# Twice as many chunks with row fetches on the sync queue, a resized row ring, and a shifted order of work in the closing pairs

A Trainium2 kernel in Tile, reviewed for correctness before it was run.

## The reference

~~~python
import numpy as np
import jax
import jax.numpy as jnp
def _softmax(x, axis=-1):
    return jax.nn.softmax(x, axis=axis)
def _gelu(x):
    return jax.nn.gelu(x, approximate=True)
def _silu(x):
    return jax.nn.silu(x)
def _sigmoid(x):
    return jax.nn.sigmoid(x)
def _layernorm(x, axis=-1, eps=1e-5):
    m = jnp.mean(x, axis=axis, keepdims=True)
    v = jnp.var(x, axis=axis, keepdims=True)
    return (x - m) / jnp.sqrt(v + eps)
def _scatter_add(tgt, idx, src, axis=0):
    return tgt.at[idx].add(src)
def _segment_sum(src, seg, n):
    return jax.ops.segment_sum(src, seg, n)
kernel_name = 'mk_rec_standalone_d1_rec_7086f9'
def setup_inputs(seed: int = 0):
    np.random.seed(seed)
    _w = jnp.asarray
    def _rec_inputs():
        import jax
        import jax.numpy as jnp
        _rk = jax.random.key(seed)
        r_batch_user = jnp.stack([jax.random.randint(jax.random.fold_in(jax.random.fold_in(_rk, 1), 0), (16384,), 18, 99999, jnp.int32), jax.random.randint(jax.random.fold_in(jax.random.fold_in(_rk, 1), 1), (16384,), 0, 99995, jnp.int32), jax.random.randint(jax.random.fold_in(jax.random.fold_in(_rk, 1), 2), (16384,), 0, 99985, jnp.int32), jax.random.randint(jax.random.fold_in(jax.random.fold_in(_rk, 1), 3), (16384,), 4, 99995, jnp.int32), jax.random.randint(jax.random.fold_in(jax.random.fold_in(_rk, 1), 4), (16384,), 6, 99990, jnp.int32), jax.random.randint(jax.random.fold_in(jax.random.fold_in(_rk, 1), 5), (16384,), 6, 100000, jnp.int32), jax.random.randint(jax.random.fold_in(jax.random.fold_in(_rk, 1), 6), (16384,), 12, 99990, jnp.int32), jax.random.randint(jax.random.fold_in(jax.random.fold_in(_rk, 1), 7), (16384,), 2, 99999, jnp.int32), jax.random.randint(jax.random.fold_in(jax.random.fold_in(_rk, 1), 8), (16384,), 1, 99986, jnp.int32), jax.random.randint(jax.random.fold_in(jax.random.fold_in(_rk, 1), 9), (16384,), 14, 99993, jnp.int32), jax.random.randint(jax.random.fold_in(jax.random.fold_in(_rk, 1), 10), (16384,), 13, 99999, jnp.int32), jax.random.randint(jax.random.fold_in(jax.random.fold_in(_rk, 1), 11), (16384,), 5, 99957, jnp.int32), jax.random.randint(jax.random.fold_in(jax.random.fold_in(_rk, 1), 12), (16384,), 1, 100001, jnp.int32), jax.random.randint(jax.random.fold_in(jax.random.fold_in(_rk, 1), 13), (16384,), 12, 99995, jnp.int32), jax.random.randint(jax.random.fold_in(jax.random.fold_in(_rk, 1), 14), (16384,), 13, 100001, jnp.int32), jax.random.randint(jax.random.fold_in(jax.random.fold_in(_rk, 1), 15), (16384,), 30, 99998, jnp.int32), jax.random.randint(jax.random.fold_in(jax.random.fold_in(_rk, 1), 16), (16384,), 18, 100001, jnp.int32), jax.random.randint(jax.random.fold_in(jax.random.fold_in(_rk, 1), 17), (16384,), 12, 100000, jnp.int32), jax.random.randint(jax.random.fold_in(jax.random.fold_in(_rk, 1), 18), (16384,), 1, 99997, jnp.int32), jax.random.randint(jax.random.fold_in(jax.random.fold_in(_rk, 1), 19), (16384,), 8, 100001, jnp.int32), jax.random.randint(jax.random.fold_in(jax.random.fold_in(_rk, 1), 20), (16384,), 12, 100000, jnp.int32), jax.random.randint(jax.random.fold_in(jax.random.fold_in(_rk, 1), 21), (16384,), 37, 99995, jnp.int32), jax.random.randint(jax.random.fold_in(jax.random.fold_in(_rk, 1), 22), (16384,), 7, 99989, jnp.int32), jax.random.randint(jax.random.fold_in(jax.random.fold_in(_rk, 1), 23), (16384,), 0, 100000, jnp.int32), jax.random.randint(jax.random.fold_in(jax.random.fold_in(_rk, 1), 24), (16384,), 9, 99998, jnp.int32), jax.random.randint(jax.random.fold_in(jax.random.fold_in(_rk, 1), 25), (16384,), 6, 99989, jnp.int32), jax.random.randint(jax.random.fold_in(jax.random.fold_in(_rk, 1), 26), (16384,), 5, 99998, jnp.int32), jax.random.randint(jax.random.fold_in(jax.random.fold_in(_rk, 1), 27), (16384,), 5, 99996, jnp.int32), jax.random.randint(jax.random.fold_in(jax.random.fold_in(_rk, 1), 28), (16384,), 6, 99984, jnp.int32), jax.random.randint(jax.random.fold_in(jax.random.fold_in(_rk, 1), 29), (16384,), 19, 99963, jnp.int32), jax.random.randint(jax.random.fold_in(jax.random.fold_in(_rk, 1), 30), (16384,), 3, 99967, jnp.int32), jax.random.randint(jax.random.fold_in(jax.random.fold_in(_rk, 1), 31), (16384,), 44, 99980, jnp.int32), jax.random.randint(jax.random.fold_in(jax.random.fold_in(_rk, 1), 32), (16384,), 6, 99998, jnp.int32), jax.random.randint(jax.random.fold_in(jax.random.fold_in(_rk, 1), 33), (16384,), 29, 99988, jnp.int32), jax.random.randint(jax.random.fold_in(jax.random.fold_in(_rk, 1), 34), (16384,), 52, 99996, jnp.int32), jax.random.randint(jax.random.fold_in(jax.random.fold_in(_rk, 1), 35), (16384,), 27, 100001, jnp.int32), jax.random.randint(jax.random.fold_in(jax.random.fold_in(_rk, 1), 36), (16384,), 0, 99997, jnp.int32), jax.random.randint(jax.random.fold_in(jax.random.fold_in(_rk, 1), 37), (16384,), 7, 99980, jnp.int32), jax.random.randint(jax.random.fold_in(jax.random.fold_in(_rk, 1), 38), (16384,), 9, 99998, jnp.int32), jax.random.randint(jax.random.fold_in(jax.random.fold_in(_rk, 1), 39), (16384,), 21, 99998, jnp.int32), jax.random.randint(jax.random.fold_in(jax.random.fold_in(_rk, 1), 40), (16384,), 0, 99994, jnp.int32), jax.random.randint(jax.random.fold_in(jax.random.fold_in(_rk, 1), 41), (16384,), 3, 99997, jnp.int32), jax.random.randint(jax.random.fold_in(jax.random.fold_in(_rk, 1), 42), (16384,), 8, 99991, jnp.int32), jax.random.randint(jax.random.fold_in(jax.random.fold_in(_rk, 1), 43), (16384,), 19, 99987, jnp.int32), jax.random.randint(jax.random.fold_in(jax.random.fold_in(_rk, 1), 44), (16384,), 20, 99994, jnp.int32), jax.random.randint(jax.random.fold_in(jax.random.fold_in(_rk, 1), 45), (16384,), 22, 99981, jnp.int32), jax.random.randint(jax.random.fold_in(jax.random.fold_in(_rk, 1), 46), (16384,), 12, 99991, jnp.int32), jax.random.randint(jax.random.fold_in(jax.random.fold_in(_rk, 1), 47), (16384,), 4, 99984, jnp.int32), jax.random.randint(jax.random.fold_in(jax.random.fold_in(_rk, 1), 48), (16384,), 20, 99995, jnp.int32), jax.random.randint(jax.random.fold_in(jax.random.fold_in(_rk, 1), 49), (16384,), 22, 100001, jnp.int32), jax.random.randint(jax.random.fold_in(jax.random.fold_in(_rk, 1), 50), (16384,), 2, 99996, jnp.int32), jax.random.randint(jax.random.fold_in(jax.random.fold_in(_rk, 1), 51), (16384,), 14, 99985, jnp.int32), jax.random.randint(jax.random.fold_in(jax.random.fold_in(_rk, 1), 52), (16384,), 4, 99996, jnp.int32), jax.random.randint(jax.random.fold_in(jax.random.fold_in(_rk, 1), 53), (16384,), 9, 99978, jnp.int32), jax.random.randint(jax.random.fold_in(jax.random.fold_in(_rk, 1), 54), (16384,), 7, 99994, jnp.int32), jax.random.randint(jax.random.fold_in(jax.random.fold_in(_rk, 1), 55), (16384,), 20, 99984, jnp.int32), jax.random.randint(jax.random.fold_in(jax.random.fold_in(_rk, 1), 56), (16384,), 23, 99994, jnp.int32), jax.random.randint(jax.random.fold_in(jax.random.fold_in(_rk, 1), 57), (16384,), 6, 99993, jnp.int32), jax.random.randint(jax.random.fold_in(jax.random.fold_in(_rk, 1), 58), (16384,), 22, 99991, jnp.int32), jax.random.randint(jax.random.fold_in(jax.random.fold_in(_rk, 1), 59), (16384,), 3, 99995, jnp.int32), jax.random.randint(jax.random.fold_in(jax.random.fold_in(_rk, 1), 60), (16384,), 9, 99988, jnp.int32), jax.random.randint(jax.random.fold_in(jax.random.fold_in(_rk, 1), 61), (16384,), 4, 99991, jnp.int32), jax.random.randint(jax.random.fold_in(jax.random.fold_in(_rk, 1), 62), (16384,), 13, 99992, jnp.int32), jax.random.randint(jax.random.fold_in(jax.random.fold_in(_rk, 1), 63), (16384,), 17, 99981, jnp.int32), jax.random.randint(jax.random.fold_in(jax.random.fold_in(_rk, 1), 64), (16384,), 5, 99997, jnp.int32), jax.random.randint(jax.random.fold_in(jax.random.fold_in(_rk, 1), 65), (16384,), 12, 99990, jnp.int32), jax.random.randint(jax.random.fold_in(jax.random.fold_in(_rk, 1), 66), (16384,), 46, 99984, jnp.int32), jax.random.randint(jax.random.fold_in(jax.random.fold_in(_rk, 1), 67), (16384,), 9, 99960, jnp.int32), jax.random.randint(jax.random.fold_in(jax.random.fold_in(_rk, 1), 68), (16384,), 26, 99988, jnp.int32)], axis=1)
        r_batch_label = jax.random.randint(jax.random.fold_in(_rk, 2), (16384, 1), 1, 99989, jnp.int32)
        return r_batch_user, r_batch_label
    r_batch_user, r_batch_label = _rec_inputs()
    def _L0_rec_setup():
        import jax, jax.numpy as jnp
        import numpy as np
        ITEM_NUM = 100000
        E = 96
        FG = [20, 20, 10, 10, 2, 2, 2, 1, 1, 1]
        F = sum(FG)
        G = len(FG)
        B = 8192
        EPS_DICE = 1e-09
        EPS_BN = 1e-05
        def _bn_eval(x, eps):
            return x * (1.0 / np.sqrt(1.0 + eps))
        def _dice(x, alpha, eps):
            p = jax.nn.sigmoid(_bn_eval(x, eps))
            return (alpha * (1.0 - p) + p) * x
        def _forward(batch_user, batch_label, emb, W1, b1, a1, W2, b2, W3, b3, Wf1, bf1, af1, Wf2, bf2, af2, Wf3, bf3, window):
            u = emb[batch_user]
            ql = emb[batch_label[:, 0]]
            q = jnp.broadcast_to(ql[:, None, :], u.shape)
            z = jnp.concatenate([q, u, q - u, q * u], axis=-1)
            h = _dice(z @ W1 + b1, a1, EPS_DICE)
            h = h @ W2 + b2
            att = h @ W3 + b3
            eff = (batch_user < ITEM_NUM)[..., None]
            pre = jnp.where(eff, u * att, 0.0)
            pooled = jnp.einsum('gf,bfe->bge', window, pre).reshape(u.shape[0], G * E)
            x = jnp.concatenate([pooled, ql], axis=-1)
            h = _dice(_bn_eval(x @ Wf1 + bf1, EPS_BN), af1, EPS_DICE)
            h = _dice(_bn_eval(h @ Wf2 + bf2, EPS_BN), af2, EPS_DICE)
            return h @ Wf3 + bf3
        key = jax.random.key(seed)
        k = jax.random.split(key, 16)
        def xav(kk, shape):
            return jax.random.normal(kk, shape, jnp.float32) * np.sqrt(2.0 / (shape[0] + shape[1]))
        emb = jax.random.normal(k[0], (ITEM_NUM + 1, E), jnp.float32) * 0.0001
        W1 = xav(k[1], (4 * E, 64))
        b1 = jnp.zeros((64,), jnp.float32)
        a1 = jax.random.uniform(k[2], (64,), jnp.float32)
        W2 = xav(k[3], (64, 16))
        b2 = jnp.zeros((16,), jnp.float32)
        W3 = xav(k[4], (16, 1))
        b3 = jnp.zeros((1,), jnp.float32)
        Wf1 = xav(k[5], ((G + 1) * E, 200))
        bf1 = jnp.zeros((200,), jnp.float32)
        af1 = jax.random.uniform(k[6], (200,), jnp.float32)
        Wf2 = xav(k[7], (200, 80))
        bf2 = jnp.zeros((80,), jnp.float32)
        af2 = jax.random.uniform(k[8], (80,), jnp.float32)
        Wf3 = xav(k[9], (80, 1))
        bf3 = jnp.zeros((1,), jnp.float32)
        wm = np.zeros((G, F), np.float32)
        s = 0
        for i, f in enumerate(FG):
            wm[i, s:s + f] = 1.0
            s += f
        window = jnp.asarray(wm)
        batch_user = jax.random.randint(k[10], (B, F), 0, ITEM_NUM + 1)
        batch_label = jax.random.randint(k[11], (B, 1), 0, ITEM_NUM)
        return dict(batch_user=batch_user, batch_label=batch_label, emb=emb, W1=W1, b1=b1, a1=a1, W2=W2, b2=b2, W3=W3, b3=b3, Wf1=Wf1, bf1=bf1, af1=af1, Wf2=Wf2, bf2=bf2, af2=af2, Wf3=Wf3, bf3=bf3, window=window)
    _L0_rec_all = _L0_rec_setup()
    _L0_rec_in = {k: v for k, v in _L0_rec_all.items() if k in ('emb', 'W1', 'b1', 'a1', 'W2', 'b2', 'W3', 'b3', 'Wf1', 'bf1', 'af1', 'Wf2', 'bf2', 'af2', 'Wf3', 'bf3', 'window', )}
    del _L0_rec_all
    return {
        "r_batch_user": r_batch_user,
        "r_batch_label": r_batch_label,
        "L0_rec_emb": _L0_rec_in["emb"],
        "L0_rec_W1": _L0_rec_in["W1"],
        "L0_rec_b1": _L0_rec_in["b1"],
        "L0_rec_a1": _L0_rec_in["a1"],
        "L0_rec_W2": _L0_rec_in["W2"],
        "L0_rec_b2": _L0_rec_in["b2"],
        "L0_rec_W3": _L0_rec_in["W3"],
        "L0_rec_b3": _L0_rec_in["b3"],
        "L0_rec_Wf1": _L0_rec_in["Wf1"],
        "L0_rec_bf1": _L0_rec_in["bf1"],
        "L0_rec_af1": _L0_rec_in["af1"],
        "L0_rec_Wf2": _L0_rec_in["Wf2"],
        "L0_rec_bf2": _L0_rec_in["bf2"],
        "L0_rec_af2": _L0_rec_in["af2"],
        "L0_rec_Wf3": _L0_rec_in["Wf3"],
        "L0_rec_bf3": _L0_rec_in["bf3"],
        "L0_rec_window": _L0_rec_in["window"],
    }
def reference(r_batch_user, r_batch_label, L0_rec_emb, L0_rec_W1, L0_rec_b1, L0_rec_a1, L0_rec_W2, L0_rec_b2, L0_rec_W3, L0_rec_b3, L0_rec_Wf1, L0_rec_bf1, L0_rec_af1, L0_rec_Wf2, L0_rec_bf2, L0_rec_af2, L0_rec_Wf3, L0_rec_bf3, L0_rec_window):
    import jax
    import jax.numpy as jnp
    def _L0_rec_ref(batch_user, batch_label, emb, W1, b1, a1, W2, b2, W3, b3, Wf1, bf1, af1, Wf2, bf2, af2, Wf3, bf3, window):
        import jax, jax.numpy as jnp
        import numpy as np
        ITEM_NUM = 100000
        E = 96
        FG = [20, 20, 10, 10, 2, 2, 2, 1, 1, 1]
        F = sum(FG)
        G = len(FG)
        B = 8192
        EPS_DICE = 1e-09
        EPS_BN = 1e-05
        def _bn_eval(x, eps):
            return x * (1.0 / np.sqrt(1.0 + eps))
        def _dice(x, alpha, eps):
            p = jax.nn.sigmoid(_bn_eval(x, eps))
            return (alpha * (1.0 - p) + p) * x
        def _forward(batch_user, batch_label, emb, W1, b1, a1, W2, b2, W3, b3, Wf1, bf1, af1, Wf2, bf2, af2, Wf3, bf3, window):
            u = emb[batch_user]
            ql = emb[batch_label[:, 0]]
            q = jnp.broadcast_to(ql[:, None, :], u.shape)
            z = jnp.concatenate([q, u, q - u, q * u], axis=-1)
            h = _dice(z @ W1 + b1, a1, EPS_DICE)
            h = h @ W2 + b2
            att = h @ W3 + b3
            eff = (batch_user < ITEM_NUM)[..., None]
            pre = jnp.where(eff, u * att, 0.0)
            pooled = jnp.einsum('gf,bfe->bge', window, pre).reshape(u.shape[0], G * E)
            x = jnp.concatenate([pooled, ql], axis=-1)
            h = _dice(_bn_eval(x @ Wf1 + bf1, EPS_BN), af1, EPS_DICE)
            h = _dice(_bn_eval(h @ Wf2 + bf2, EPS_BN), af2, EPS_DICE)
            return h @ Wf3 + bf3
        return _forward(batch_user, batch_label, emb, W1, b1, a1, W2, b2, W3, b3, Wf1, bf1, af1, Wf2, bf2, af2, Wf3, bf3, window)
    y = _L0_rec_ref(r_batch_user, r_batch_label, L0_rec_emb, L0_rec_W1, L0_rec_b1, L0_rec_a1, L0_rec_W2, L0_rec_b2, L0_rec_W3, L0_rec_b3, L0_rec_Wf1, L0_rec_bf1, L0_rec_af1, L0_rec_Wf2, L0_rec_bf2, L0_rec_af2, L0_rec_Wf3, L0_rec_bf3, L0_rec_window)
    return y
~~~

## The kernel before

This version passed the check below.

~~~python
from contextlib import ExitStack
import numpy as np
import concourse.bass as bass
import concourse.tile as tile
from concourse import mybir
from concourse._compat import with_exitstack
from concourse.masks import make_identity
F32 = mybir.dt.float32
I32 = mybir.dt.int32
U8 = mybir.dt.uint8
AF = mybir.ActivationFunctionType
ALU = mybir.AluOpType
PSUM = bass.MemoryType.PSUM
P = 128
B, F, E, G = 16384, 69, 96, 10
ITEM_NUM = 100000
H1, H2 = 64, 16
D1, D2 = 200, 80
DH = D1 // 2
BLK = 512
NBLK = B // BLK
NQ = BLK // P
NT = F * NQ
NCOL = NT + NQ
NPAIR = NBLK * F // 2
S_DICE = float(1.0 / np.sqrt(1.0 + 1e-9))
S_BN = float(1.0 / np.sqrt(1.0 + 1e-5))
NIDS = 4
NUT, NQUT = 8, 6
CLOSE = 9
HALVES = slice(0, BLK // 2), slice(BLK // 2, BLK)
NV = 4
PER_BANK = 512 // F
ROW_BYTES = 4 * E
SLOT = 3
SP_STEPS = 17
SP_FIRST = 8
SP_AHEAD = 24
SP_CHUNKS = [2 * (int(SP_STEPS * s) + SP_FIRST) + 1 for s in range(64)]
SP_RING = 4
ACT_ROWS = 8
ACT_FIRST = 4
ACT_GROUP = 3
ACT_AHEAD = 5
ACT_CHUNKS = [2 * ((s + 1) * P // ACT_ROWS + ACT_AHEAD) for s in range(0)]
ACT_RING = 4
SINGLES = SP_CHUNKS + ACT_CHUNKS
NSB = (len(SINGLES) + P - 1) // P
NSEM = 4
RING_BYTES = 4096
def chunk_of(c):
    return divmod(c, F)
class Pack:
    def __init__(self, **shapes):
        self.places, self.width = {}, 0
        for name, (row, n, m) in shapes.items():
            self.places[name] = slice(row, row + n), slice(self.width, self.width + m)
            self.width += m
    def of(self, tile, name):
        p, c = self.places[name]
        return tile[p, c]
    def fill(self, **values):
        t = np.zeros((P, self.width), np.float32)
        for name, v in values.items():
            p, c = self.places[name]
            t[p, c] = v
        return t
NEAR = Pack(
    W1=(0, E, 4 * H1),
    b1=(E, 1, H1),
    a1=(0, P, 1),
    W2T=(0, H2, 2 * H1),
    W3=(0, H2, 1),
    b2=(0, H2, 1),
    b3=(0, P, 1),
)
FAR = Pack(
    Wq=(0, E, D1),
    Wf2=(0, DH, 2 * D2),
    Wf3=(0, D2, 1),
    bf1=(0, DH, 2),
    af1=(0, DH, 2),
    bf2=(0, D2, 1),
    af2=(0, D2, 1),
    bf3=(0, P, 1),
)
FIELDS = Pack(
    Wg=(0, P, D1 // NV * E),
    window=(0, P, F),
)
@with_exitstack
def rec_kernel(
    ctx: ExitStack,
    tc: tile.TileContext,
    idx0: bass.AP,
    idx: bass.AP,
    emb: bass.AP,
    rows: bass.AP,
    single_rows: bass.AP,
    near: bass.AP,
    far: bass.AP,
    fields: bass.AP,
    out: bass.AP,
    ring: bass.AP,
):
    nc = tc.nc
    row_bytes = rows.bitcast(U8).rearrange("(o n) k -> o (n k)", o=1)
    const = ctx.enter_context(tc.tile_pool(name="const", bufs=1))
    ipool = ctx.enter_context(tc.tile_pool(name="ipool", bufs=2))
    upool = ctx.enter_context(tc.tile_pool(name="upool", bufs=19))
    ypool = ctx.enter_context(tc.tile_pool(name="ypool", bufs=3))
    ppool = ctx.enter_context(tc.tile_pool(name="ppool", bufs=6))
    bpool = ctx.enter_context(tc.tile_pool(name="bpool", bufs=2))
    xpool = ctx.enter_context(tc.tile_pool(name="xpool", bufs=1))
    ids = {0: const.tile([P, NCOL], I32, name="ids0")}
    nc.sync.dma_start(out=ids[0], in_=idx0)
    def load_ids(n):
        t = ipool.tile([P, NIDS, NCOL], I32, tag="ids", name=f"ids{n}")
        nc.sync.dma_start(out=t.rearrange("p b n -> p (b n)"), in_=idx[(n - 1) // NIDS])
        for k in range(NIDS):
            ids[n + k] = t[:, k, :]
    offsets = const.tile([P, NSB, P], I32, name="offsets")
    nc.sync.dma_start(out=offsets.rearrange("p b r -> p (b r)"), in_=single_rows)
    nc.vector.tensor_scalar(offsets, offsets, 3, None, ALU.mult)
    nc.vector.tensor_scalar(offsets, offsets, 7, None, ALU.logical_shift_left)
    wn = const.tile([P, NEAR.width], F32, name="wn")
    nc.sync.dma_start(out=wn, in_=near)
    wf = const.tile([P, FAR.width], F32, name="wf")
    nc.sync.dma_start(out=wf, in_=far)
    wv = const.tile([P, FIELDS.width], F32, name="wv")
    nc.sync.dma_start(out=wv, in_=fields)
    ident = const.tile([P, P], F32, name="ident")
    make_identity(nc, ident)
    w1 = NEAR.of(wn, "W1").rearrange("e (k h) -> e k h", h=H1)
    Cq = const.tile([E + 1, H1], F32, name="Cq")
    nc.vector.tensor_add(Cq[0:E, :], w1[:, 0, :], w1[:, 2, :])
    nc.vector.tensor_copy(Cq[E : E + 1], NEAR.of(wn, "b1"))
    AW = const.tile([P, H1], F32, name="AW")
    nc.vector.memset(AW[E:P, :], 0.0)
    nc.vector.tensor_copy(AW[E:P, 0 : H1 // 2], ident[E:P, E:P])
    nc.vector.tensor_sub(AW[0:E], w1[:, 1, :], w1[:, 2, :])
    BW = const.tile([P, H1], F32, name="BW")
    nc.vector.memset(BW[E:P, :], 0.0)
    nc.vector.tensor_copy(BW[E:P, H1 // 2 : H1], ident[E:P, E:P])
    nc.vector.tensor_copy(BW[0:E], w1[:, 3, :])
    uTs = [const.tile([P, BLK], F32, name=f"uT{i}") for i in range(NUT)]
    quTs = [const.tile([P, BLK], F32, name=f"quT{i}") for i in range(NQUT)]
    cT = const.tile([P, 2, BLK], F32, name="cT")
    qTs = []
    for i in range(2):
        t = const.tile([E + 1, BLK], F32, name=f"qT{i}")
        nc.vector.memset(t[E : E + 1, :], 1.0)
        qTs.append(t)
    a1c = NEAR.of(wn, "a1")
    na1c = const.tile([P, 1], F32, name="na1c")
    nc.vector.tensor_scalar(na1c, a1c, -1.0, 1.0, ALU.mult, ALU.add)
    w3 = NEAR.of(wn, "W3")
    w3b = const.tile([H2, E], F32, name="w3b")
    nc.vector.tensor_copy(w3b, w3.to_broadcast([H2, E]))
    b2m = const.tile([H2, P], F32, name="b2m")
    nc.vector.tensor_copy(b2m, NEAR.of(wn, "b2").to_broadcast([H2, P]))
    vrep = const.tile([P, E], F32, name="vrep")
    bb = const.tile([P, 1], F32, name="bb")
    wq = FAR.of(wf, "Wq")
    wf2 = FAR.of(wf, "Wf2").rearrange("e (k n) -> e k n", n=D2)
    wf3 = FAR.of(wf, "Wf3")
    bf1c = [FAR.of(wf, "bf1")[:, i : i + 1] for i in range(2)]
    af1c = [FAR.of(wf, "af1")[:, i : i + 1] for i in range(2)]
    bf2c = FAR.of(wf, "bf2")
    af2c = FAR.of(wf, "af2")
    bf3c = FAR.of(wf, "bf3")
    res = const.tile([P, NBLK * NQ], F32, name="res")
    def dice_weights(b, a, name):
        sb, sa, sna = (const.tile(list(b.shape), F32, name=f"{name}_{k}") for k in range(3))
        nc.vector.tensor_scalar_mul(sb, b, S_BN * S_DICE)
        nc.vector.tensor_scalar_mul(sa, a, S_BN)
        nc.vector.tensor_scalar(sna, a, -S_BN, S_BN, ALU.mult, ALU.add)
        return sb, sa, sna
    dice1 = [dice_weights(b, a, f"dice1_{i}") for i, (b, a) in enumerate(zip(bf1c, af1c))]
    dice2 = dice_weights(bf2c, af2c, "dice2")
    with tc.tile_pool(name="prep_ps", bufs=1, space=PSUM) as pps:
        pv = pps.tile([P, E], F32, name="pv")
        nc.tensor.matmul(pv, NEAR.of(wn, "W2T"), w3b, start=True, stop=True)
        nc.vector.tensor_copy(vrep, pv)
        pb = pps.tile([P, 1], F32, name="pb")
        nc.tensor.matmul(pb, b2m, w3, start=True, stop=True)
        nc.vector.tensor_add(bb, pb, NEAR.of(wn, "b3"))
    ps_tr = ctx.enter_context(tc.tile_pool(name="ps_tr", bufs=2, space=PSUM))
    ps_h = ctx.enter_context(tc.tile_pool(name="ps_h", bufs=2, space=PSUM))
    ps_x = ctx.enter_context(tc.tile_pool(name="ps_x", bufs=2, space=PSUM))
    ps_p = ctx.enter_context(tc.tile_pool(name="ps_p", bufs=1, space=PSUM))
    V = const.tile([E, F, D1], F32, name="V")
    wg = FIELDS.of(wv, "Wg").rearrange("p (n e) -> p n e", e=E)
    window = FIELDS.of(wv, "window")
    def field_weights(k):
        x, q = divmod(k, NV)
        x0, x1 = x * PER_BANK, min((x + 1) * PER_BANK, D1 // NV)
        pv = ps_x.tile([E, PER_BANK, F], F32, tag="x", name=f"pV{k}")[:, 0 : x1 - x0, :]
        at = slice(32 * q, 32 * q + G)
        for x in range(x0, x1):
            nc.tensor.matmul(pv[:, x - x0, :], wg[at, x, :], window[at], start=True, stop=True)
        copy = nc.scalar.copy if k % 2 else nc.vector.tensor_copy
        n = q * (D1 // NV)
        copy(V[:, :, n + x0 : n + x1], pv.rearrange("e n f -> e f n"))
    def gather(table, dst, index):
        nc.gpsimd.indirect_dma_start(
            out=dst,
            out_offset=None,
            in_=table,
            in_offset=bass.IndirectOffsetOnAxis(ap=index, axis=0),
        )
    def call(f, *args):
        return lambda: f(*args)
    places = {}
    class Singles:
        def __init__(self, name, engine, kind, chunks, first, buffers, group):
            self.name, self.engine, self.kind, self.group = name, engine, kind, group
            self.chunks, self.first, self.buffers = chunks, first, buffers
            self.sems = [tc.alloc_semaphore(f"{name}{k}") for k in range(NSEM)]
            self.given = [0] * NSEM
        def load(self, s, start):
            i, stop = self.first + s, min(P, start + self.group)
            _, values = nc.values_load_multi_w_load_instructions(
                offsets[i % P : i % P + 1, i // P, start:stop],
                engines=[self.kind],
                min_val=0,
                max_val=ITEM_NUM * ROW_BYTES,
                skip_runtime_bounds_check_because="offsets of rows of the table",
            )
            self.values = dict(enumerate(values, start))
        def fetch(self, s, start, stop):
            b, k = self.buffers[s % len(self.buffers)], s % NSEM
            for r in range(start, stop):
                if r % self.group == 0:
                    self.load(s, r)
                d = self.engine.dma_start(
                    out=ring[r : r + 1, b], in_=row_bytes[:, bass.ds(self.values[r], ROW_BYTES)]
                ).then_inc(self.sems[k], 16)
                tc.no_tile_sem_insts.add(d.ins.name)
                tc.declare_no_dep(d.ins, group=f"ring{b}", reason="a buffer's readers have waited for its rows")
                fresh.setdefault(b, []).append(d.ins)
            if stop == P:
                for ins in fresh.pop(b):
                    tc.add_to_no_dep_group(f"ring{b}", ins)
                self.given[k] += 16 * P
                places[self.chunks[s]] = b, self.sems[k], self.given[k]
    fresh = {}
    def single(c, t):
        return places.get(c) if t == SLOT else None
    def wait_for_single(c, t):
        if single(c, t):
            nc.tensor.wait_ge(*single(c, t)[1:])
    def read_rows(op, out, u, c, t, other, **how):
        at = single(c, t)
        ins = op(out, ring[:, at[0]].bitcast(F32) if at else u[:, 4 * (c % 2) + t, :], other, **how)
        if at:
            tc.declare_no_dep(ins.ins, group=f"ring{at[0]}", reason="waited for by semaphore")
    def head_gather(n):
        q = bpool.tile([P, NQ, E], F32, tag="q", name=f"q{n}")
        for k in range(NQ):
            gather(emb, q[:, k, :], ids[n][:, NT + k : NT + k + 1])
        return q
    def head_turn(n, q):
        pq = ps_x.tile([E, BLK], F32, tag="x", name=f"pq{n}")
        for k in range(NQ):
            nc.tensor.transpose(pq[:, k * P : (k + 1) * P], q[:, k, :], ident)
        nc.vector.tensor_copy(qTs[n % 2][0:E, 0:BLK], pq)
    def head_rows(n):
        for h in range(2):
            pc = ps_x.tile([P, BLK], F32, tag="x", name=f"pc{n}_{h}")
            nc.tensor.matmul(
                pc[E:P, :], Cq[:, h * H1 // 2 : (h + 1) * H1 // 2], qTs[n % 2], start=True, stop=True
            )
            nc.vector.tensor_copy(cT[E:P, h, :], pc[E:P])
    def label_rows(c):
        k = c % F
        places = [(uTs, NUT), (quTs, NQUT)]
        return [
            lambda t=t, h=h, m=m: nc.scalar.copy(t[c % m][E:P, :], cT[E:P, h, :])
            for h, (t, m) in enumerate(places)
            if k < m
        ]
    def fetch(i, between={}):
        u = upool.tile([P, 8, E], F32, tag="u", name=f"u{i}")
        for j in range(2):
            c = 2 * i + j
            n, k = chunk_of(c)
            ptr = ps_tr.tile([E, BLK], F32, tag="tr", name=f"ptr{c}")
            for t in range(NQ):
                for work in between.get((j, t), ()):
                    work()
                if single(c, t):
                    wait_for_single(c, t)
                else:
                    gather(rows, u[:, 4 * j + t, :], ids[n][:, 4 * k + t : 4 * k + t + 1])
                read_rows(nc.tensor.transpose, ptr[:, t * P : (t + 1) * P], u, c, t, ident)
            nc.vector.tensor_copy(uTs[c % NUT][0:E], ptr)
            nc.vector.tensor_tensor(quTs[c % NQUT][0:E], ptr, qTs[n % 2][0:E], ALU.mult)
    def hidden(i):
        ph = ps_h.tile([P, BLK], F32, tag="h", name=f"ph{i}")
        sums = [(2 * i + j, ph[j * H1 : (j + 1) * H1, :]) for j in range(2)]
        for c, p in sums:
            nc.tensor.matmul(p, AW, uTs[c % NUT], start=True, stop=False)
        for c, p in sums:
            nc.tensor.matmul(p, BW, quTs[c % NQUT], start=False, stop=True)
        y = ypool.tile([P, BLK], F32, tag="y", name=f"y{i}")
        nc.scalar.activation(y, ph, AF.Sigmoid, scale=S_DICE)
        phs[i], ys[i] = ph, y
    def gate(i):
        nc.scalar.activation(ys[i], ys[i], AF.Identity, bias=a1c, scale=na1c)
        nc.vector.tensor_mul(ys[i], phs.pop(i), ys[i])
    def attend(c):
        i, j = divmod(c, 2)
        pa = ps_x.tile([E, BLK], F32, tag="x", name=f"pa{c}")
        at = slice(j * H1, (j + 1) * H1)
        nc.tensor.matmul(pa, vrep[at], ys[i][at], start=True, stop=True)
        pres[c] = ppool.tile([E, BLK], F32, tag="pre", name=f"pre{c}")
        nc.vector.scalar_tensor_tensor(pres[c], pa, bb[0:E], uTs[c % NUT][0:E], ALU.add, ALU.mult)
    def top1(c):
        n, k = chunk_of(c)
        if k == 0:
            p1s[n] = [ps_p.tile([DH, BLK], F32, tag=f"p{h}", name=f"p1_{n}_{h}") for h in range(2)]
            for h, p in enumerate(p1s[n]):
                nc.tensor.matmul(p, wq[:, h * DH : (h + 1) * DH], qTs[n % 2][0:E], start=True, stop=False)
        pre = pres.pop(c)
        for h, p in enumerate(p1s[n]):
            nc.tensor.matmul(p, V[:, k, h * DH : (h + 1) * DH], pre, start=False, stop=(k == F - 1))
    def top1_last(n):
        for s in HALVES:
            for k in (F - 2, F - 1):
                for h, p in enumerate(p1s[n]):
                    weights = V[:, k, h * DH : (h + 1) * DH]
                    nc.tensor.matmul(p[:, s], weights, pres[n * F + k][:, s], start=False, stop=(k == F - 1 and s is HALVES[1]))
    def top1_gates(n):
        x1s[n] = xpool.tile([DH, 2, BLK], F32, tag="x1", name=f"x1_{n}")
        gs = [xpool.tile([DH, BLK], F32, tag=f"g{h}", name=f"g1_{n}_{h}") for h in range(2)]
        def first(h):
            nc.scalar.activation(gs[h], p1s[n][h], AF.Sigmoid, bias=dice1[h][0], scale=S_BN * S_DICE)
        def second(h):
            _, sa, sna = dice1[h]
            nc.scalar.activation(gs[h], gs[h], AF.Identity, bias=sa, scale=sna)
            nc.vector.scalar_tensor_tensor(x1s[n][:, h, :], p1s[n][h], bf1c[h], gs[h], ALU.add, ALU.mult)
        return [call(f, h) for f in (first, second) for h in range(2)]
    def top2(n):
        x2 = xpool.tile([D2, BLK], F32, tag="x2", name=f"x2_{n}")
        g2 = xpool.tile([DH, BLK], F32, tag="g0", name=f"g2_{n}")[0:D2]
        p2 = ps_x.tile([D2, BLK], F32, tag="x", name=f"p2_{n}")
        for i in range(2):
            nc.tensor.matmul(p2, wf2[:, i, :], x1s[n][:, i, :], start=(i == 0), stop=(i == 1))
        x2s[n] = x2
        sb, sa, sna = dice2
        def first():
            nc.scalar.activation(g2, p2, AF.Sigmoid, bias=sb, scale=S_BN * S_DICE)
        def second():
            nc.scalar.activation(g2, g2, AF.Identity, bias=sa, scale=sna)
            nc.vector.scalar_tensor_tensor(x2, p2, bf2c, g2, ALU.add, ALU.mult)
        return [first, second]
    def top3(n):
        x2 = x2s.pop(n)
        p3 = ps_x.tile([P, NQ], F32, tag="x", name=f"p3_{n}")
        for k in range(NQ):
            nc.tensor.matmul(p3[:, k : k + 1], x2[:, k * P : (k + 1) * P], wf3, start=True, stop=True)
        nc.vector.tensor_scalar(res[:, n * NQ : (n + 1) * NQ], p3, bf3c, None, ALU.add)
    def store(n0, n1):
        p4 = ps_x.tile([n1 - n0, P], F32, tag="x", name=f"p4_{n0}")
        nc.tensor.transpose(p4, res[:, n0:n1], ident)
        r = ypool.tile([P, BLK], F32, tag="y", name=f"r{n0}")[0 : n1 - n0, 0:P]
        nc.vector.tensor_copy(r, p4)
        nc.sync.dma_start(out=out[n0 * P : n1 * P].rearrange("(m p) o -> m (p o)", p=P), in_=r)
    def finish():
        n = NBLK - 1
        x1 = xpool.tile([DH, 2, BLK], F32, tag="x1", name="x1_last")
        g1 = [xpool.tile([DH, BLK], F32, tag=f"g{h}", name=f"g1_last_{h}") for h in range(2)]
        x2 = xpool.tile([D2, BLK], F32, tag="x2", name="x2_last")
        g2 = ypool.tile([P, BLK], F32, tag="y", name="g2_last")[0:D2]
        r = ypool.tile([P, BLK], F32, tag="y", name="r_last")[0:1]
        p2 = [ps_x.tile([D2, BLK // 2], F32, tag="x", name=f"p2_last_{k}") for k in range(2)]
        p3 = [ps_h.tile([1, BLK // 2], F32, tag="h", name=f"p3_last_{k}") for k in range(2)]
        sb, sa, sna = dice2
        for s in HALVES:
            for h in range(2):
                nc.scalar.activation(
                    g1[h][:, s], p1s[n][h][:, s], AF.Sigmoid, bias=dice1[h][0], scale=S_BN * S_DICE
                )
            nc.scalar.activation(g1[0][:, s], g1[0][:, s], AF.Identity, bias=dice1[0][1], scale=dice1[0][2])
            nc.vector.tensor_scalar(g1[1][:, s], g1[1][:, s], dice1[1][2], dice1[1][1], ALU.mult, ALU.add)
            for h in (1, 0):
                nc.vector.scalar_tensor_tensor(
                    x1[:, h, s], p1s[n][h][:, s], bf1c[h], g1[h][:, s], ALU.add, ALU.mult
                )
        for s, p in zip(HALVES, p2):
            for h in (1, 0):
                nc.tensor.matmul(p, wf2[:, h, :], x1[:, h, s], start=(h == 1), stop=(h == 0))
            nc.scalar.activation(g2[:, s], p, AF.Sigmoid, bias=sb, scale=S_BN * S_DICE)
            nc.vector.tensor_scalar(g2[:, s], g2[:, s], sna, sa, ALU.mult, ALU.add)
            nc.vector.scalar_tensor_tensor(x2[:, s], p, bf2c, g2[:, s], ALU.add, ALU.mult)
        for s, p in zip(HALVES, p3):
            nc.tensor.matmul(p, wf3, x2[:, s], start=True, stop=True)
            nc.vector.tensor_scalar(r[:, s], p, bf3c[0:1], None, ALU.add)
        nc.sync.dma_start(out=out[n * BLK :].rearrange("p o -> o p"), in_=r)
    pres, p1s, x1s, x2s, qs, phs, ys = ({} for _ in range(7))
    plan = {}
    def at(step, *work):
        plan.setdefault(step, []).extend(work)
    by_sync = Singles("sp", nc.sync, mybir.EngineType.SP, SP_CHUNKS, 0, range(SP_RING), 32)
    for s, m in enumerate(SP_CHUNKS):
        at(max(0, m // 2 - SP_AHEAD), lambda s=s: by_sync.fetch(s, 0, P))
    by_scalar = Singles(
        "act",
        nc.scalar,
        mybir.EngineType.Activation,
        ACT_CHUNKS,
        len(SP_CHUNKS),
        range(SP_RING, SP_RING + ACT_RING),
        32,
    )
    def scalar_rows(i, first, last):
        row, stop = (min(i * ACT_ROWS + n, len(ACT_CHUNKS) * P) for n in (first, last))
        while row < stop:
            s, start = divmod(row, P)
            n = min(P - start, stop - row)
            by_scalar.fetch(s, start, start + n)
            row += n
    c = NPAIR - CLOSE
    last = NPAIR - 1
    gates, tops2, tops3 = {}, {}, {}
    late = []
    def tops(step, chunks):
        for m in chunks:
            at(step, call(top1, m))
            n, k = chunk_of(m)
            if k == F - 1:
                gates[step], tops2[step + 1], tops3[step + 2] = n, n, n
    def busy(i):
        jobs = []
        if i in gates:
            jobs += top1_gates(gates[i])
        if i in tops2:
            jobs += top2(tops2[i])
        if i in tops3:
            top3(tops3[i])
        for m in (2 * i - 2, 2 * i - 1):
            if m >= F:
                jobs += label_rows(m)
        rows = [(r, min(r + ACT_GROUP, ACT_ROWS)) for r in range(ACT_FIRST if i >= 2 else 0, ACT_ROWS, ACT_GROUP)]
        while rows or jobs:
            if rows and i < c:
                scalar_rows(i, *rows.pop(0))
            else:
                rows = []
            if jobs:
                jobs.pop(0)()
    for i in range(c):
        if i >= 2:
            at(i, call(hidden, i - 2), call(scalar_rows, i, 0, ACT_FIRST))
        if i >= 3:
            at(i, call(attend, 2 * i - 6), call(attend, 2 * i - 5))
        if i >= 2:
            at(i, call(gate, i - 2))
        if i >= 4:
            due = late + [2 * i - 8, 2 * i - 7]
            late = [due.pop()] if due[-1] % F == 0 else []
            tops(i, due)
        at(i, call(busy, i), call(fetch, i))
    def hide(k):
        hidden(k)
        gate(k)
    def attends(k):
        attend(2 * k)
        attend(2 * k + 1)
    def both(k):
        return [2 * k, 2 * k + 1]
    at(c, call(hide, c - 2), call(attends, c - 3))
    tops(c, late + both(c - 4))
    at(c, call(fetch, c, {(1, 0): [call(hide, c - 1)]}))
    at(c + 1, call(attends, c - 2))
    tops(c + 1, both(c - 3))
    at(c + 1, call(attends, c - 1))
    tops(c + 1, both(c - 2))
    at(c + 1, call(fetch, c + 1, {(1, 0): [call(hide, c)]}))
    for i in range(c + 2, c + 5):
        tops(i, both(i - 3))
        at(i, call(attends, i - 2), call(fetch, i, {(1, 0): [call(hide, i - 1)]}))
    i = c + 5
    tops(i, both(i - 3))
    at(i, call(attends, i - 2))
    for i in range(c + 5, NPAIR):
        between = {
            (0, 2): [call(hide, i - 1)],
            (0, 3): [call(top1, 2 * i - 4)],
            (1, 0): [call(top1, 2 * i - 3)],
            (1, 2): [call(attends, i - 1)],
        }
        at(i, call(fetch, i, between))
    at(last, call(store, 0, (NBLK - 1) * NQ))
    at(NPAIR, call(top1, 2 * last - 2), call(hide, last), call(top1, 2 * last - 1))
    at(NPAIR, call(attends, last), call(top1_last, NBLK - 1), finish)
    for n in range(NBLK):
        first = n * F // 2
        if n > 0:
            if n % NIDS == 1:
                at(max(0, first - 50), call(load_ids, n))
            at(first - 14, lambda n=n: qs.__setitem__(n, head_gather(n)))
            at(first - 11, lambda n=n: head_turn(n, qs.pop(n)))
            at(first - 9, call(head_rows, n))
    for k in range(NV * ((D1 // NV + PER_BANK - 1) // PER_BANK)):
        at(k // 8, call(field_weights, k))
    with tc.manual_schedule():
        qs[0] = head_gather(0)
        head_turn(0, qs.pop(0))
        head_rows(0)
        for m in range(NUT):
            for job in label_rows(m):
                job()
        for i in range(NPAIR + 1):
            for work in plan.pop(i, []):
                work()
    assert not plan
def kernel(**inputs):
    import concourse.bacc as bacc
    from concourse.bass_utils import run_bass_kernel_spmd
    x = {k.removeprefix("L0_rec_").removeprefix("r_"): np.asarray(v) for k, v in inputs.items()}
    user = x["batch_user"].reshape(NBLK, NQ, P, F).transpose(0, 2, 3, 1).reshape(NBLK, P, NT)
    labels = x["batch_label"].reshape(NBLK, NQ, P).transpose(0, 2, 1)
    ids = np.concatenate([user, labels], axis=2)
    groups = np.concatenate([ids[1:], ids[:1]], axis=0).reshape(-1, NIDS, P, NCOL)
    def side_by_side(a, n):
        return a.reshape(n, -1, a.shape[1]).transpose(1, 0, 2).reshape(-1, n * a.shape[1])
    singles = np.zeros((P, NSB, P), np.int32)
    for s, m in enumerate(SINGLES):
        n, k = chunk_of(m)
        singles[s % P, s // P] = ids[n][:, 4 * k + SLOT]
    wg, wv = np.zeros((NV, 32, D1 // NV, E), np.float32), np.zeros((NV, 32, F), np.float32)
    wg[:, :G] = x["Wf1"][: G * E].reshape(G, E, NV, D1 // NV).transpose(2, 0, 3, 1)
    wv[:, :G] = x["window"]
    arrays = {
        "idx0": ids[0],
        "idx": groups.transpose(0, 2, 1, 3).reshape(-1, P, NIDS * NCOL),
        "emb": x["emb"],
        "rows": np.concatenate([x["emb"][:ITEM_NUM], np.zeros((1, E), np.float32)], axis=0),
        "single_rows": singles.reshape(P, -1),
        "near": NEAR.fill(
            W1=side_by_side(x["W1"], 4),
            b1=x["b1"],
            a1=np.tile(x["a1"], 2)[:, None],
            W2T=np.tile(x["W2"].T, 2),
            W3=x["W3"],
            b2=x["b2"][:, None],
            b3=x["b3"],
        ),
        "far": FAR.fill(
            Wq=x["Wf1"][G * E :],
            Wf2=side_by_side(x["Wf2"], 2),
            Wf3=x["Wf3"],
            bf1=x["bf1"].reshape(2, DH).T,
            af1=x["af1"].reshape(2, DH).T,
            bf2=x["bf2"][:, None],
            af2=x["af2"][:, None],
            bf3=x["bf3"],
        ),
        "fields": FIELDS.fill(Wg=wg.reshape(P, -1), window=wv.reshape(P, F)),
    }
    arrays = {f"in_{k}": np.ascontiguousarray(v) for k, v in arrays.items()}
    nc = bacc.Bacc("TRN2", target_bir_lowering=False, num_devices=1, dynamic_dma_scratch_size=RING_BYTES)
    args = [
        nc.dram_tensor(k, v.shape, mybir.dt.from_np(v.dtype), kind="ExternalInput").ap() for k, v in arrays.items()
    ]
    out = nc.dram_tensor("out_0", (B, 1), F32, kind="ExternalOutput").ap()
    ring = nc.alloc_sbuf_tensor("ring", [P, SP_RING + ACT_RING, ROW_BYTES], U8).ap()
    with tile.TileContext(nc) as tc:
        rec_kernel(tc, *args, out, ring)
    r = run_bass_kernel_spmd(nc, [arrays], core_ids=[0])
    return r.results[0]["out_0"]
~~~

## The change

The change moves more of the embedding gather off the GpSimd queue: 128 chunks instead of 64 now have their fourth group of 128 rows fetched by individual DMAs on the sync queue. The rows go to a ring of six buffers instead of four, and the unused scalar ring shrinks to one buffer to save SBUF. Because the chunks are now 8.5 pairs apart, the fetch is placed 16 pairs ahead. In the closing pairs the hidden layer and the first pooled matmul are issued one transpose earlier so that TensorE waits less.

~~~diff
--- before.py
+++ after.py
@@ -32,19 +32,19 @@
 NV = 4
 PER_BANK = 512 // F
 ROW_BYTES = 4 * E
 SLOT = 3
-SP_STEPS = 17
+SP_STEPS = 8.5
 SP_FIRST = 8
-SP_AHEAD = 24
-SP_CHUNKS = [2 * (int(SP_STEPS * s) + SP_FIRST) + 1 for s in range(64)]
-SP_RING = 4
+SP_AHEAD = 16
+SP_CHUNKS = [2 * (int(SP_STEPS * s) + SP_FIRST) + 1 for s in range(128)]
+SP_RING = 6
 ACT_ROWS = 8
 ACT_FIRST = 4
 ACT_GROUP = 3
 ACT_AHEAD = 5
 ACT_CHUNKS = [2 * ((s + 1) * P // ACT_ROWS + ACT_AHEAD) for s in range(0)]
-ACT_RING = 4
+ACT_RING = 1
 SINGLES = SP_CHUNKS + ACT_CHUNKS
 NSB = (len(SINGLES) + P - 1) // P
 NSEM = 4
 RING_BYTES = 4096
@@ -485,10 +485,10 @@
     tops(i, both(i - 3))
     at(i, call(attends, i - 2))
     for i in range(c + 5, NPAIR):
         between = {
-            (0, 2): [call(hide, i - 1)],
-            (0, 3): [call(top1, 2 * i - 4)],
+            (0, 1): [call(hide, i - 1)],
+            (0, 2): [call(top1, 2 * i - 4)],
             (1, 0): [call(top1, 2 * i - 3)],
             (1, 2): [call(attends, i - 1)],
         }
         at(i, call(fetch, i, between))
~~~

## The check

The check is the build for the chip, then a run in the instruction-level simulator with its race detector on. The run must end, and the outputs must be finite and agree with the reference within bounds. The ways it can end:

A. it passes
B. a data race: two accesses to the same memory (SBUF, PSUM or DRAM) that nothing orders, a PSUM bank conflict among them
C. a semaphore race: a wait that different increments can meet, or an increment or clear that is not ordered with a wait and can change what the wait sees
D. deadlock or hang: instructions wait on each other for ever, whether the build finds the cycle, the simulator stops, or the run times out
E. NaN or inf turns up in an output or on the way
F. wrong values: finite, but they differ from the reference by more than the check allows
G. a read of memory that was never written or still holds another tile's data, or an access out of bounds
H. the build refuses the kernel: no space, an operand or instruction that the hardware rules do not allow, or a check of the builder such as low-precision accumulation
I. the chip stops the program with an error

## The review, before the run

**Indices and space.** The last entry of `SP_CHUNKS` is 2*(1079+8)+1 = 2175, in pair 1087 of 1104. `NSB` stays 1, and `offsets[i % P ...]` now reaches partition 127, which `singles` fills. The ring goes from 8 to 7 buffers of 384 bytes, so space is not a problem. `places` is filled at least 8 pairs before the chunk is read. Safe.

**Offsets.** Multiplying by 3 gives at most 300000, which is exact in fp32, and the shift is bitwise. Unchanged and safe.

**Ring data, write after read.** Chunk s uses buffer s%6. Its DMAs are exempt only from earlier DMAs in group `ring{b}`. The transposes call `declare_no_dep` but are never added to the group, so a new DMA still waits for the transpose that read chunk s-6. That transpose is traced at about pair 8.5s-43, and the DMA at about 8.5s-8, so the dependency exists. Safe.

**Ring data, read after write.** The transposes drop the automatic dependency. They rely only on `nc.tensor.wait_ge(*single(c, t)[1:])`.

**Semaphores.** This is the place that deserves the least trust. `fetch` takes `b, k = self.buffers[s % len(self.buffers)], s % NSEM`, and `NSEM` is still 4 while the ring is now 6.

With four buffers and four semaphores, DMAs of s+4 reused both the buffer and the semaphore of s. The write-after-read wait on the transpose of s therefore also placed the increments of s+4 after TensorE's wait for s.

With six buffers, the DMAs of s+4 go to buffer (s+4)%6, last read by chunk s-2. They wait for the transpose of s-2, which precedes the wait for s on TensorE.

At the start it is plainest. Chunks 0 to 5 fill six fresh buffers, so no ring reader holds the sync queue back. Chunk 0 and chunk 4 each put 128*16 = 2048 on `sp0`. TensorE's wait for chunk 0 is `sp0 >= 2048`, while up to 4096 can arrive with nothing ordering chunk 4's increments after that wait. Some of chunk 4's increments can stand in for missing ones of chunk 0.

The Trainium skill's DMA page warns of exactly this: two DMAs in flight on one semaphore let the later one's early completions fill the earlier one's count. It also says that completion is not FIFO per issuing engine.

`SP_AHEAD = 16` does not help. It sets only the place in the code, and the sync engine runs ahead until a wait stops it. `load_ids` is the other recurring user of that queue; it comes every 138 pairs and waits on gathers much further back. No other line orders the two. A coarse dependency over the whole ring is unlikely, since the groups are per buffer and the earlier version needed readers to ignore other buffers' fetches.

In simulated time chunk 0 probably lands long before its wait, so the values would come out right. The race detector should still object.

**Semaphore size.** Each semaphore now reaches 32*2048 = 65536, against 32768 before. A 16-bit limit in the builder would refuse this; nothing shown states one.

**Closing order.** `hide(i-1)` at (0,1) needs the `uTs` and `quTs` of pair i-1, written in the previous fetch. `top1(2*i-4)` needs `pres` from `attends(i-2)`, issued at (1,2) of the previous step, or at the head of step c+5 for the first trip. `ps_h`, `ps_x` and `ps_tr` rotate as before, and all dependencies point backward in program order. No deadlock is seen.

**PSUM and numerics.** Accumulation groups, start flags and arithmetic are unchanged. Safe.

Chances: A 13%, B 7%, C 68%, D 2%, E 1%, F 2%, G 1%, H 5%, I 1%.

Forecast: C

## The result

The version failed with a semaphore race.

~~~text
SemaphoreRace: SP (I-3622) increments semaphore 100:sp0 from 2048 to 2064 and is not ordered after PE (I-1737)'s wait for it >= 2048, which can be met by SP (I-279) (incremented it to 16), SP (I-280) (incremented it to 32), SP (I-281) (incremented it to 48), SP (I-282) (incremented it to 64), SP (I-283) (incremented it to 80), SP (I-284) (incremented it to 96), SP (I-285) (incremented it to 112), SP (I-286) (incremented it to 128), SP (I-287) (incremented it to 144), SP (I-288) (incremented it to 160), SP (I-289) (incremented it to 176), SP (I-290) (incremented it to 192), SP (I-291) (incremented it to 208), SP (I-292) (incremented it to 224), SP (I-293) (incremented it to 240), SP (I-294) (incremented it to 256), SP (I-295) (incremented it to 272), SP (I-296) (incremented it to 288), SP (I-297) (incremented it to 304), SP (I-298) (incremented it to 320), SP (I-299) (incremented it to 336), SP (I-300) (incremented it to 352), SP (I-301) (incremented it to 368), SP (I-302) (incremented it to 384), SP (I-303) (incremented it to 400), SP (I-304) (incremented it to 416), SP (I-305) (incremented it to 432), SP (I-306) (incremented it to 448), SP (I-307) (incremented it to 464), SP (I-308) (incremented it to 480), SP (I-309) (incremented it to 496), SP (I-310) (incremented it to 512),  [cut]
~~~

## The repair

A later version passed the same check. Against the failing version:

~~~diff
--- before.py
+++ after.py
@@ -46,7 +46,7 @@
 ACT_RING = 1
 SINGLES = SP_CHUNKS + ACT_CHUNKS
 NSB = (len(SINGLES) + P - 1) // P
-NSEM = 4
+NSEM = 6
 RING_BYTES = 4096
 def chunk_of(c):
     return divmod(c, F)
~~~

## Why

**The fault.** `fetch` picks the buffer and the semaphore separately: `b, k = self.buffers[s % len(self.buffers)], s % NSEM`. The change set `SP_RING = 6` and left `NSEM = 4`, so a semaphore comes round two chunks earlier than a buffer does.

The sync queue issues the row DMAs in order, but nothing in the code directly holds a fetch's increments behind the wait for the earlier fetch on the same semaphore. Only the ring orders them, in an indirect way. A row DMA into buffer b waits for the transpose that last read b. On TensorE that transpose comes after `nc.tensor.wait_ge(*single(c, t)[1:])` for the same chunk. The increments of chunk s+NSEM are therefore held behind the wait of chunk s+NSEM-SP_RING.

- Before: s+4-4 = s. The next increments on a semaphore come after the wait for chunk s.
- After: s+4-6 = s-2. They come after the wait for chunk s-2, which TensorE passes before it reaches the wait for s.

**The message.** `sp0` serves s = 0, 4, 8 and so on, and each chunk gives 128 increments of 16, which is 2048. The increment "from 2048 to 2064" is the 129th, so I-3622 belongs to s = 4, and is its row 0 if the increments land in the order of issue. The wait `>= 2048` on PE is the one for s = 0, which is chunk 17 in pair 8. The listed increments begin with I-279, which takes `sp0` to 16, the first row of s = 0.

Chunks 0 to 5 go to six buffers that no transpose has read yet, so s = 4 has no ring reader to wait for. `SP_AHEAD = 16` puts its fetch at step 26 in the code, later than pair 8. That orders nothing between the sync queue and TensorE. The increments of s = 4 can then count toward the 2048 that is meant to prove that s = 0 has landed. The tool names the first pair; by the arithmetic above every later pair s and s+4 has the same gap.

**The repair.** `NSEM = 6` makes `b` and `k` turn with the same period. Chunk s+6 reuses both the buffer and the semaphore of s, and its DMAs wait for the transpose of s, which follows the wait for s. This is a cure, since it restores a real ordering and does not merely hide a report. The same arithmetic gives the condition NSEM >= SP_RING. Going back to `SP_RING = 4` with `NSEM = 4` should also restore the order (not run).

The repair also lowers the peak value. `sp0` and `sp1` get 22 chunks each, up to 45056, where four semaphores would have reached 65536.

**Lines with no part in it.** The change in `SP_STEPS` and the count of 128 set the spacing and the number of the chunks, which do not enter the arithmetic above. `SP_AHEAD` moves code positions. `ACT_RING = 1` resizes a ring that the empty `ACT_CHUNKS` never uses. The reordered `between` work in the closing pairs was kept in the passing version.

**Not settled.** Whether the failing version would have given right values was not shown, since the run stopped at the race. On that point the message shows no more than that, in that run, `sp0` stood at 2048 when I-3622 added to it. Whether 65536 would have been a problem later is also open.

## On a chip

It could do harm: the Trainium skill's DMA page (DMA: Bandwidth & Descriptors) reports that two DMAs in flight on one semaphore let the later one's early completions fill the earlier one's count, with stale partitions observed on trn2. Here TensorE could then transpose a ring buffer in which a late row of chunk s is still missing. That needs a row to be late by the time TensorE reaches its wait, and no run above shows how often this would happen.

## The review in hindsight

The review forecast C and named the pair that the tool reported: chunks 0 and 4 on `sp0`, with TensorE's wait at 2048. The step that decided it was setting the two periods side by side, "`NSEM` is still 4 while the ring is now 6". It then asked which reader the DMAs of s+4 really wait for and found chunk s-2 in place of s. It also refused to count `SP_AHEAD = 16` as ordering, and looked through the sync queue's other work for something that would hold it back.

It kept 5% for a builder refusal, for which it named a semaphore value of 65536. The build did reach the simulator, so that suspicion did not come first. No real flaw is seen.

## What to carry to other kernels

When one semaphore serves several transfers in turn, each with its own wait, find the line that holds the next user's increments until the previous wait has passed or the previous transfer is complete; it may be a buffer dependency elsewhere. If buffers and semaphores turn by separate counts, redo that arithmetic whenever either count changes: here the semaphore count had to be at least the buffer count. A fetch's place in the code does not hold back an engine that runs ahead until a wait stops it.
